# A change to a kernel

A Trainium2 kernel in raw Bass. Each change is traced through the code before it is run; then its result is given, and at the end why.

## The inputs

The reference program's inputs, by name, type and shape:

~~~text
L0_attn_x: float32 [2, 1024, 128]
L0_attn_wq: float32 [16, 64, 128]
L0_attn_wk: float32 [16, 64, 128]
L0_attn_wv: float32 [16, 64, 128]
L0_attn_wo: float32 [128, 1024]
L0_ffn_Wqkv: float32 [6, 128, 3072]
L0_ffn_q_scale: float32 [6, 64]
L0_ffn_k_scale: float32 [6, 64]
L0_ffn_Wo: float32 [6, 1024, 128]
L0_ffn_ln_g: float32 [6, 128]
L0_ffn_ln_b: float32 [6, 128]
L0_ffn_W1: float32 [6, 128, 682]
L0_ffn_b1: float32 [6, 682]
L0_ffn_W2: float32 [6, 341, 128]
L0_ffn_b2: float32 [6, 128]
L1_attn_norm_w: float32 [128]
L1_attn_Wq: float32 [128, 1024]
L1_attn_Wkv: float32 [128, 2048]
L1_attn_Wo: float32 [1024, 128]
L1_attn_q_gamma: float32 [16, 64]
L1_attn_k_gamma: float32 [16, 64]
L1_ffn_router_w: float32 [16, 128]
L1_ffn_bias: float32 [16]
L1_ffn_gate_w: float32 [16, 128, 128]
L1_ffn_up_w: float32 [16, 128, 128]
L1_ffn_down_w: float32 [16, 128, 128]
L1_ffn_sh_gate_w: float32 [128, 256]
L1_ffn_sh_up_w: float32 [128, 256]
L1_ffn_sh_down_w: float32 [256, 128]
~~~

## The kernel

This version passes the check below. Parts that the changes do not touch are left out, as marked.

~~~python
from contextlib import ExitStack
import numpy as np
import concourse.bass as bass
from concourse import mybir
from concourse.alu_op_type import AluOpType as ALU
F32 = mybir.dt.float32
F32R = mybir.dt.float32r
BF16 = mybir.dt.bfloat16
ACT = mybir.ActivationFunctionType
AX = mybir.AxisListType
P = 128
B, S, D = 2, 1024, 128
N = B * S
NT = N // P
# ... lines 15 to 20 left out
NF = len(FFN_PARTS)
CH = 512
NCH = N // CH
E, F = 16, 128
NE = E + 2
GROUPS, TOP_GROUPS, TOP_K, ROUTE_SCALE = 4, 2, 4, 2.5
LN_EPS = 1e-5
RMS_EPS = float(np.finfo(np.float32).eps)
# ... lines 29 to 32 left out
START = 4
def spread(ap, axis, n):
    a = ap.unsqueeze(axis)
    shape = list(a.shape)
    shape[axis] = n
    return a.broadcast_to(shape)
class Chain:
    def __init__(self, engine, sem, start=0):
        self.engine, self.sem, self.start, self.count = engine, sem, start, 0
    def link(self, instruction):
        instruction.then_inc(self.sem, 1)
        self.count += 1
        self.engine.wait_ge(self.sem, self.start + self.count)
# ... lines 46 to 65 left out
def norm_statistics(nc, dve, link, x, stats, mv, count):
    for t in range(count):
        last = nc.vector.bn_stats(stats[:, t, :], x[:, t, :])
    link(last)
    for t in range(count):
        last = nc.vector.bn_aggr(mv[:, t, :], stats[:, t, :])
    link(last)
def load_and_norm(nc, m, d):
    HT = NT // 2
    with ExitStack() as ctx:
# ... lines 76 to 116 left out
        def _(dve):
            chain = Chain(dve, dchain)
            def statistics(h):
                half = slice(h * HT, (h + 1) * HT)
                norm_statistics(nc, dve, chain.link, m.x[:, half, :], stats[:, half, :], mv[:, half, :], HT)
                nc.vector.tensor_scalar(veps[:, half], mv[:, half, 1], LN_EPS, None, ALU.add).then_inc(veps_ready, 1)
# ... lines 123 to 126 left out
            for t in range(NT):
                if t % HT == 0:
                    dve.wait_ge(rstd_ready, t // HT + 1)
                nc.vector.tensor_scalar(xn[:, t, :], m.x[:, t, :], mv[:, t, 0:1], rstd[:, t:t + 1],
                                        ALU.subtract, ALU.mult).then_inc(xn_ready, 1)
# ... lines 132 to 152 left out
def causal_attention(nc, m, d):
# ... lines 154 to 156 left out
    owner = [o for n in groups_of for o in {1: "d", 2: "ad", 3: "add", 4: "adad"}[n]]
# ... lines 158 to 167 left out
    with ExitStack() as ctx:
# ... lines 169 to 189 left out
        names = ("s_ps max_done least_done diff_done exp_done factor_done sum_done scale_done norm_done "
                 "t_ps ev_act ev_dve pv_ps ot_ready pm_ps pm_out zeroed cleared rot_done").split()
        (s_ps, max_done, least_done, diff_done, exp_done, factor_done, sum_done, scale_done,
# ... lines 193 to 227 left out
        def _(pe):
            def scores(g, i, c):
# ... lines 230 to 233 left out
                elif c == 0 and qi == 4:
# ... lines 235 to 293 left out
            for g in range(0, PAIRS):
                for i in range(UNITS):
# ... lines 296 to 301 left out
                    elif qi in (5, 6, 7):
# ... lines 303 to 336 left out
        def _(act):
# ... lines 338 to 348 left out
            def exponentials(g, i, c):
# ... lines 350 to 353 left out
                for e in range(2):
                    nc.scalar.activation(prob[:, i % 4, e, c * CH:c * CH + n], psS[:, s % 2, e, 0:n], ACT.Exp,
                                         bias=nmax[:, i % 2, c, e:e + 1], accum_out=rsum[:, i % 2, c, e:e + 1])\
                        .then_inc(exp_done, 1)
            def factors(g, i):
                act.wait_ge(diff_done, START + g * LARGE + large(i) + 1)
                nc.scalar.activation(factor[:, i % 2, :, :], diff[:, i % 2, :, :], ACT.Exp).then_inc(factor_done, 1)
# ... lines 361 to 380 left out
            for g in range(0, PAIRS):
                for i in range(UNITS):
# ... lines 383 to 386 left out
                    elif qi in (2, 4):
                        queries_out(use(g, i) - 1, 1 - half, qi // 4)
                    elif qi == 7:
# ... lines 390 to 407 left out
        def _(pool):
            def normalise(g, i, c):
                n = width(i, c)
                pool.wait_ge(scale_done, START + g * UNITS + i + 1)
                nc.gpsimd.tensor_tensor(prob[:, i % 4, :, c * CH:c * CH + n], prob[:, i % 4, :, c * CH:c * CH + n],
                                        spread(scale[:, i % 2, c, :], 2, n), ALU.mult).then_inc(norm_done, 1)
# ... lines 414 to 426 left out
            nc.gpsimd.tensor_tensor(m.rot[:, :, :, :], m.rot_base[:, :, :, :], spread(m.rot_scale[:, :, :], 1, S // P),
                                    ALU.mult).then_inc(rot_done, 1)
# ... lines 429 to 433 left out
        def _(dve):
# ... lines 435 to 438 left out
            def add_out(n, k):
                dve.wait_ge(pm_ps, n + 1)
                cols = slice(k % 4 * CH, (k % 4 + 1) * CH)
                v.tensor_tensor(m.branchT[:, cols], m.branchT[:, cols], psM[:, :], ALU.add).then_inc(pm_out, 1)
            def maximum(g, i, c):
                s, n = chunk(i, c), width(i, c)
                dve.wait_ge(s_ps, START + g * NCK + s + 1)
                v.tensor_reduce(nmax[:, i % 2, c, :], psS[:, s % 2, :, 0:n], AX.X, ALU.max, negate=True).then_inc(max_done, 1)
                if c == 1:
# ... lines 448 to 452 left out
                    v.tensor_tensor(diff[:, i % 2, :, :], spread(least[:, i % 2, :], 1, 2), nmax[:, i % 2, :, :],
                                    ALU.subtract).then_inc(diff_done, 1)
            def scales(g, i):
                dve.wait_ge(exp_done, START + g * 2 * NCK + 2 * chunk(i + 1))
                dve.wait_ge(norm_done, START + g * NCK + chunk(i - 1))
                if chunks_of[i] == 1:
                    v.reciprocal(scale[:, i % 2, 0, :], rsum[:, i % 2, 0, :]).then_inc(scale_done, 1)
                    return
                u = START + g * 3 * LARGE + 3 * large(i)
                dve.wait_ge(factor_done, START + g * LARGE + large(i) + 1)
                v.tensor_tensor(parts[:, i % 2, :, :], factor[:, i % 2, :, :], rsum[:, i % 2, :, :], ALU.mult)\
                    .then_inc(sum_done, 1)
                dve.wait_ge(sum_done, u + 1)
                v.tensor_tensor(total[:, i % 2, :], parts[:, i % 2, 0, :], parts[:, i % 2, 1, :], ALU.add).then_inc(sum_done, 1)
                dve.wait_ge(sum_done, u + 2)
                v.reciprocal(rinv[:, i % 2, :], total[:, i % 2, :]).then_inc(sum_done, 1)
                dve.wait_ge(sum_done, u + 3)
                v.tensor_tensor(scale[:, i % 2, :, :], factor[:, i % 2, :, :], spread(rinv[:, i % 2, :], 1, 2), ALU.mult)\
# ... lines 471 to 482 left out
            for g in range(0, PAIRS):
                for i in range(UNITS):
# ... lines 485 to 487 left out
                    elif qi in (3, 6):
# ... lines 489 to 538 left out
def windowed_layers(nc, m, d):
# ... lines 540 to 543 left out
    with ExitStack() as ctx:
# ... lines 545 to 809 left out
        def _(act):
# ... lines 811 to 859 left out
            def ffn_normalise(layer, n):
                act.wait_ge(fshift_done, chunk(layer, n // 4 - 1) + 1)
                for t in range(T4):
                    last = nc.scalar.activation(fx[:, t, :], fx[:, t, :], ACT.Identity, scale=rstd[:, t:t + 1],
                                                bias=shift[:, t:t + 1])
                last.then_inc(fx_ready, 1)
            def ffn_back(region, layer, n):
                act.wait_ge(ffn_in, START + (layer + 1) * 48)
                act.wait_ge(tr_ps, turns.number(region, layer, n, "B", "all"))
                nc.scalar.activation(fxT[:, :], psC[:, turns.bank(region, n, "B"), :], ACT.Identity, scale=ln_g, bias=ln_b)\
                    .then_inc(tr_act, 1)
            def gelu(region, layer, n, i):
                f0, width = FFN_PARTS[i]
                act.wait_ge(tr_ps, turns.number(region, layer, n, f"G{i}", "all"))
                nc.scalar.activation(hid[0:width, i, :], psC[0:width, turns.bank(region, n, f"G{i}"), :], ACT.Gelu,
                                     bias=cols[0:width, 3 + NF + i:4 + NF + i]).then_inc(tr_act, 1)
# ... lines 876 to 941 left out
        def _(dve):
# ... lines 943 to 946 left out
            def rotate(layer, n, what, part):
# ... lines 948 to 951 left out
                if part == "cos":
# ... lines 953 to 957 left out
                cos = spread(table[:, a, :], 1, H)
                sin = spread(table[:, a + 1, :].rearrange("p (c f) -> p c f", c=2), 1, H)
                if part == "cos":
                    nc.vector.tensor_tensor(t1[:, x, :].rearrange("p (h f) -> p h f", f=DH),
                                            src.rearrange("p h c f -> p h (c f)"), cos, ALU.mult)
                else:
                    nc.vector.tensor_tensor(t2[:, x, :].rearrange("p (h c f) -> p h c f", c=2, f=DH // 2),
                                            src[:, :, ::-1, :], sin, ALU.mult).then_inc(rot_done, 1)
            def norms(layer, n, what):
                x = "kq".index(what)
                dve.wait_ge(pchain, START + 6 * (tile(layer, n) - START) + (-3, -1)[x])
                dve.wait_ge(sq_done, START + 2 * (tile(layer, n) - START) + x + 1)
                nc.vector.tensor_reduce(ss[:, x, :], sq[:, x, :].rearrange("p (h f) -> p h f", f=DH), AX.X, ALU.add)\
                    .then_inc(ss_done, 1)
            def subtract_maximum(region, layer, n):
                dve.wait_ge(s_ps, tile(layer, n) + 1)
                scores = psD[:, :].rearrange("p (h j) -> p h j", j=2 * WIN)
                nc.vector.tensor_reduce(mx[:, :], scores, AX.X, ALU.max).then_inc(max_done, 1)
# ... lines 976 to 978 left out
                nc.vector.tensor_tensor(prob[:, :, :, :].rearrange("p h e j -> p e h j"),
                                        psD[:, :].rearrange("p (e h j) -> p e h j", e=2, j=2 * WIN),
                                        spread(mx[:, :].rearrange("p (e h) -> p e h", e=2), 3, 2 * WIN),
                                        ALU.subtract).then_inc(sub_done, 1)
            def row_sums(layer, n):
                dve.wait_ge(exp_done, tile(layer, n) + 1)
                nc.vector.tensor_reduce(rs[:, :].rearrange("p (e h) -> p h e", e=2), prob[:, :, :, :], AX.X, ALU.add)\
                    .then_inc(sums_done, 1)
                dve.wait_ge(sums_done, tile(layer, n) + 1)
                nc.vector.reciprocal(rr[:, :], rs[:, :]).then_inc(sum_done, 1)
            def weighted(region, layer, n):
                dve.wait_ge(sum_done, tile(layer, n) + 1)
                dve.wait_ge(o_ps, tile(layer, n) + 3)
                nc.vector.tensor_tensor(o[:, :, :, :].rearrange("p h e f -> p e h f"),
                                        psD[:, :].rearrange("p (e h f) -> p e h f", e=2, f=DH),
                                        spread(rr[:, :].rearrange("p (e h) -> p e h", e=2), 3, DH),
                                        ALU.mult).then_inc(norm_done, 1)
            def residual(region, layer, n):
# ... lines 997 to 1001 left out
                nc.vector.tensor_tensor(m.xb[:, c], m.xa[:, c], psC[:, bank, 0:P], ALU.add)\
                    .then_inc(tr_dve, 1)
            def ffn_statistics(region, layer, n):
# ... lines 1005 to 1016 left out
                nc.vector.tensor_tensor(veps[:, :], veps[:, :], mv[:, :, 1], ALU.add).then_inc(fstat_done, 1)
            def ffn_offsets(layer, n):
                dve.wait_ge(frstd_done, chunk(layer, n // 4 - 1) + 1)
                nc.vector.scalar_tensor_tensor(out=shift[:, :], in0=mv[:, :, 0], scalar=-1.0, in1=rstd[:, :],
                                               op0=ALU.mult, op1=ALU.mult).then_inc(fshift_done, 1)
            def gated(region, layer, n, i):
# ... lines 1023 to 1025 left out
                nc.vector.scalar_tensor_tensor(out=hid[0:width, i, :], in0=psC[0:width, turns.bank(region, n, f"U{i}"), :],
                                               scalar=cols[0:width, 3 + i:4 + i], in1=hid[0:width, i, :],
                                               op0=ALU.add, op1=ALU.mult).then_inc(tr_dve, 1)
            def ffn_out(region, layer, n):
# ... lines 1030 to 1033 left out
                nc.vector.scalar_tensor_tensor(out=m.xa[:, a:a + CH], in0=psC[:, turns.bank(region, n, "Y"), :], scalar=b2,
                                               in1=m.xb[:, a:a + CH], op0=ALU.add, op1=ALU.add).then_inc(tr_dve, 1)
            def slot(region, layer, n, project_next=True, scores_next=True, ffn=True, attend=True):
# ... lines 1037 to 1046 left out
                if project_next:
                    rotate(layer, n + 2, "k", "cos")
                    rotate(layer, n + 2, "k", "sin")
                    norms(layer, n + 2, "k")
# ... lines 1051 to 1059 left out
                if project_next:
                    norms(layer, n + 2, "q")
# ... lines 1062 to 1074 left out
            for n in range(2):
                for what in "kq":
                    norms(0, n, what)
# ... lines 1078 to 1089 left out
        def _(pool):
            def chain(layer, n):
                return START + 4 + 6 * (tile(layer, n) - START + 1)
            def add(layer, n, what):
                x = "kq".index(what)
                pool.wait_ge(rot_done, START + 2 * (tile(layer, n) - START) + x + 1)
                nc.gpsimd.tensor_tensor(t1[:, x, :], t1[:, x, :], t2[:, x, :], ALU.add).then_inc(pchain, 1)
            def clamp(layer, n, what):
                x = "kq".index(what)
                pool.wait_ge(ss_done, START + 2 * (tile(layer, n) - START) + x + 1)
                nc.gpsimd.tensor_tensor(idle[:, :], m.minus_half[:, 0:1], m.minus_half[:, 0:1], ALU.add)
# ... lines 1101 to 1105 left out
            def normed(layer, n, what, count):
                x, u = "kq".index(what), n % 2
                pool.wait_ge(pchain, count)
                nc.gpsimd.tensor_tensor(hat[:, u, 1 - x, :].rearrange("p (hp e f) -> p e hp f", e=2, f=DH),
                                        t1[:, x, :].rearrange("p (e hp f) -> p e hp f", e=2, f=DH),
                                        spread(rn[:, x, :].rearrange("p (e hp) -> p e hp", e=2), 3, DH),
                                        ALU.mult).then_inc(khat_done, 1)
# ... lines 1113 to 1120 left out
            def table(layer, place):
                pool.wait_ge(scale_in, START + 16 * layer)
                pool.wait_ge(rot_done, START + 2 * (layer * NT - NT + place + 8) + 2)
                nc.gpsimd.tensor_tensor(m.rot[:, place, :, :], m.rot_base[:, place, :, :], m.rot_scale[:, :, :], ALU.mult)\
                    .then_inc(table_done, 1)
            def slot(region, layer, n, project_next=True, scores_next=True, ffn=True, shifted=True):
                f = n % 4 if ffn else None
                count = chain(layer, n)
# ... lines 1129 to 1133 left out
                if scores_next:
                    add(layer, n + 1, "q")
# ... lines 1136 to 1139 left out
                if project_next:
                    add(layer, n + 2, "k")
# ... lines 1142 to 1155 left out
            add(0, 0, "k")
# ... lines 1157 to 1168 left out
def second_norm(nc, m, d):
    with ExitStack() as ctx:
# ... lines 1171 to 1179 left out
        router_w = sb("router_w", [D, E])
# ... lines 1181 to 1183 left out
        psL = ps("psL", [P, NT, E])
# ... lines 1185 to 1191 left out
        def _(sp):
# ... lines 1193 to 1197 left out
            sp.dma_start(m.r_bias[:, :], d["router_bias"].partition_broadcast(P)).then_inc(m.bias_in, 16)
# ... lines 1199 to 1222 left out
        @block.scalar
        def _(act):
            act.wait_ge(offset_done, 1)
            for t in range(NT):
                nc.scalar.activation(xn[:, t, :], m.x[:, t, :], ACT.Identity, scale=scale[:, 0, t:t + 1],
                                     bias=offset[:, t:t + 1]).then_inc(xn_ready, 1)
            act.wait_ge(in_, 32)
            for c in range(NCH):
                act.wait_ge(r_ps, c + 1)
                nc.scalar.activation(m.xrT[:, c * CH:(c + 1) * CH], psN[:, c % 2, :], ACT.Copy, scale=norm_w[:, 0:1])\
                    .then_inc(r_ready, 1)
            act.wait_ge(logits_ps, 1)
            nc.scalar.activation(m.r_score[:, :, :], psL[:, :, :], ACT.Sigmoid).then_inc(score_done, 1)
        @block.gpsimd
        def _(pool):
            pool.wait_ge(stat_done, 2)
            nc.gpsimd.tensor_tensor(scale[:, 0, :], least[:, 0, :], m.minus_half[:, 0:NT], ALU.pow).then_inc(pow_done, 1)
            pool.wait_ge(pow_done, 1)
            nc.gpsimd.tensor_tensor(offset[:, :], negative[:, :], scale[:, 0, :], ALU.mult).then_inc(offset_done, 1)
            nc.gpsimd.tensor_tensor(scale[:, 1, :], least[:, 1, :], m.minus_half[:, 0:NT], ALU.pow).then_inc(pow_done, 1)
        @block.vector
        def _(dve):
            chain = Chain(dve, dchain)
            v = nc.vector
            for c in range(NCH):
                first = c * CH + c * CH // S + 1
                v.tensor_tensor(m.branchT[:, c * CH:(c + 1) * CH], m.branchT[:, c * CH:(c + 1) * CH],
                                m.xa[:, first:first + CH], ALU.add).then_inc(dchain, 1)
            chain.count = NCH
            for c in range(NCH):
                dve.wait_ge(x_ps, T4 * (c + 1))
                tiles = slice(T4 * c, T4 * (c + 1))
                last = v.tensor_tensor(m.x[:, tiles, :], m.x[:, tiles, :],
                                       psX[:, c, :].rearrange("p (t f) -> p t f", f=D), ALU.add)
            chain.link(last)
            norm_statistics(nc, dve, chain.link, m.x, stats, mv, NT)
            v.tensor_scalar(negative[:, :], mv[:, :, 0], -1.0, None, ALU.mult).then_inc(stat_done, 1)
            chain.link(v.tensor_scalar(least[:, 0, :], mv[:, :, 1], LN_EPS, None, ALU.add))
            v.scalar_tensor_tensor(out=least[:, 1, :], in0=least[:, 0, :], scalar=RMS_EPS, in1=mv[:, :, 1],
                                   op0=ALU.mult, op1=ALU.add).then_inc(stat_done, 1)
            dve.wait_ge(pow_done, 2)
            for t in range(NT):
                v.tensor_scalar(xr[:, t, :], m.x[:, t, :], mv[:, t, 0:1], scale[:, 1, t:t + 1],
                                ALU.subtract, ALU.mult).then_inc(xr_ready, 1)
# ... lines 1267 to 1278 stand in the diff
                v.tensor_tensor(beats[:, :, i, 0:i], x[:, :, 0:i], x[:, :, i:i + 1].broadcast_to([P, NT, i]),
                                ALU.is_ge)
# ... lines 1281 to 1316 stand in the diff
    KP = TB // 2
    SLOTS = B * 2 * KP
    HALF = SLOTS // B
    UNITS = 4
    USES, FIRST = 14, 10
    with ExitStack() as ctx:
        sb, ps, sem = tensors(ctx, nc, "c_")
        gamma, w, wo = m.c_gamma, m.c_w, m.c_wo
        factor = sb("factor", [P, PAIRS + 1, 2])
        fac = sb("fac", [P, 2])
        qk = sb("qk", [P, NT, 2 * P])
        V = sb("V", [P, NT, P])
        sq = sb("sq", [P, 4, 2 * P])
        hat = sb("hat", [P, 2, 4, 2 * P])
        ss = sb("ss", [P, 2, 4, 4])
        rn = sb("rn", [P, 2, 4, 4])
        Q = sb("Q", [P, N])
        K = sb("K", [P, N])
        prob = sb("prob", [P, 2, 2, 2, QW])
        pairs = sb("pairs", [P, 2, 2, QW])
        acc = sb("acc", [P, 2, 2, QW])
        heads = sb("heads", [P, QW])
        rec = sb("rec", [P, QW])
        OT = sb("OT", [P, QW])
        psS = ps("psS", [P, 2, 2, QW])
        psO = ps("psO", [P, QW])
        psP = ps("psP", [P, 2, BANK])
        names = ("s_ps tanh_done exp_done pv_ps pair_done sum_done heads_done pp_ps pp_out sq_done "
                 "red_done ss_done rn_done hat_done ot_ready factor_done cleared rchain").split()
        (s_ps, tanh_done, exp_done, pv_ps, pair_done, sum_done, heads_done, pp_ps, pp_out, sq_done,
         red_done, ss_done, rn_done, hat_done, ot_ready, factor_done, cleared, rchain) = sems = [sem(name) for name in names]
        g_in, w_in, wo_in = m.g_in, m.w_in, m.c_wo_in
        start_semaphores(nc, "c", sems + [g_in, w_in, wo_in])
        block = ctx.enter_context(nc.Block())
        def use(g, i, u):
            return START + FIRST + g * B * USES + i // HALF * USES + u
        def unit(g, v):
            return START + g * UNITS + v
        @block.sync
        def _(sp):
            for u, done in enumerate((m.e_in_even, m.e_in_odd)):
                sp.dma_start(m.e_w_gu[:, u, :, :], d["e_gate_up"][u]).then_inc(done, 16)
                sp.dma_start(m.e_w_down[:, u, :], d["e_down"][u]).then_inc(done, 16)
            for g in range(0, PAIRS):
                sp.wait_ge(pp_ps, use(g, 0, 8))
# ... lines 1362 to 1369 left out
        def _(pe):
            def scores(g, i):
                b, qh, kp = i // HALF % B, i // KP % 2, i % KP
                pe.wait_ge(tanh_done, START + g * SLOTS + i)
                if i % HALF == 0:
                    pe.wait_ge(pp_out, use(g, i, 0) - 3)
                elif i % HALF == 2:
                    pe.wait_ge(pp_out, use(g, i, 0) - 1)
# ... lines 1378 to 1395 left out
            def bank(n):
                pe.wait_ge(pp_out, n - 1)
# ... lines 1398 to 1411 left out
            def transposes(n, u, groups, i, x):
                bank(n)
                pe.wait_ge(hat_done, groups)
# ... lines 1415 to 1443 left out
            pe.wait_ge(pp_out, START + 8)
# ... lines 1445 to 1447 left out
            for g in range(0, PAIRS):
                for i in range(SLOTS):
                    half, p = i // HALF, i % HALF
                    b = 1 - half
                    groups = START + 2 + g * 4 + 2 * half
                    scores(g, i + 1)
                    if p == 0:
                        if half == 1:
                            pe.wait_ge(w_in, START + (g + 2) * 16)
                        queries_keys(use(g, i, 0), 0, b, 0)
                    elif p == 1:
                        key_sums(use(g, i, 2), 2, g, 2 * half)
                    elif p == 2:
                        queries_keys(use(g, i, 4), 4, b, 3)
                    elif p == 3:
                        values_in(use(g, i, 6), 6, b, 1)
                    elif p == 4:
                        transposes(use(g, i, 8), 8, groups + 1, 0, 1)
                    elif p == 5:
                        key_sums(use(g, i, 9), 9, g, 2 * half + 1)
                    elif p == 6:
                        transposes(use(g, i, 11), 11, groups + 2, 1, 1)
                    elif p == 7:
                        transposes(use(g, i, 12), 12, groups + 2, 1, 0)
                    values(g, i)
                    if p == 0:
                        queries_keys(use(g, i, 1), 1, b, 1)
                    elif p == 1:
                        queries_keys(use(g, i, 3), 3, b, 2)
                    elif p == 2:
                        values_in(use(g, i, 5), 5, b, 0)
                    elif p == 3:
                        project_out(use(g, i, 7), 7, g, 2 * half)
                    elif p == 5:
                        transposes(use(g, i, 10), 10, groups + 1, 0, 0)
                    elif p == 7:
                        project_out(use(g, i, 13), 13, g, 2 * half + 1)
            key_sums(use(PAIRS, 0, 0), 0, PAIRS, 0)
            project_out(use(PAIRS, 0, 1), 1, PAIRS, 0)
        @block.scalar
        def _(act):
            for t2 in range(4):
                act.wait_ge(pp_ps, START + t2 + 1)
                nc.scalar.activation(qk[:, 2 * t2:2 * t2 + 2, :], psP[:, t2 % 2, :].rearrange("p (t f) -> p t f", f=2 * P),
                                     ACT.Copy).then_inc(pp_out, 1)
            for i in range(2):
# ... lines 1494 to 1507 stand in the diff
                    nc.scalar.activation(prob[:, i % 2, :, :, :], psS[:, :, :, :], ACT.Tanh, scale=1.0 / SOFTCLAMP)\
                        .then_inc(tanh_done, 1)
                    act.wait_ge(tanh_done, START + g * SLOTS + i + 1)
                    nc.scalar.activation(prob[:, i % 2, :, :, :], prob[:, i % 2, :, :, :], ACT.Exp,
                                         scale=SOFTCLAMP * DH ** -0.5).then_inc(exp_done, 1)
        @block.gpsimd
        def _(pool):
            def squares(landed, b, i, groups):
                pool.wait_ge(pp_out, landed)
                tiles = slice(b * TB + 4 * i, b * TB + 4 * i + 4)
                pool.wait_ge(red_done, groups)
                nc.gpsimd.tensor_tensor(sq[:, :, :], qk[:, tiles, :], qk[:, tiles, :], ALU.mult).then_inc(sq_done, 1)
            def norms(i, groups):
                pool.wait_ge(ss_done, groups + 1)
                nc.gpsimd.tensor_tensor(rn[:, i, :, :], ss[:, i, :, :],
                                        m.minus_half[:, 0:16].rearrange("p (t h) -> p t h", h=4), ALU.pow)\
                    .then_inc(rn_done, 1)
            def normed(b, i, groups, read):
                tiles = slice(b * TB + 4 * i, b * TB + 4 * i + 4)
                pool.wait_ge(rn_done, groups + 1)
                pool.wait_ge(pp_ps, read)
                nc.gpsimd.tensor_tensor(hat[:, i, :, :].rearrange("p t (h f) -> p t h f", f=DH),
                                        qk[:, tiles, :].rearrange("p t (h f) -> p t h f", f=DH),
                                        spread(rn[:, i, :, :], 3, DH), ALU.mult).then_inc(hat_done, 1)
            def divide(reciprocal, projected):
                pool.wait_ge(pp_out, reciprocal + 1)
                pool.wait_ge(pp_ps, projected)
                nc.gpsimd.tensor_tensor(OT[:, :], heads[:, :], rec[:, :], ALU.mult).then_inc(ot_ready, 1)
            def add_keys(g, i):
                pool.wait_ge(pair_done, START + g * SLOTS + i + 1)
                adds = START + (KP - 1) * (g * UNITS + i // KP) + i % KP
                pool.wait_ge(sum_done, adds - 1)
                a = acc[:, i // KP % 2, :, :]
                nc.gpsimd.tensor_tensor(a, a, pairs[:, i % 2, :, :], ALU.add).then_inc(sum_done, 1)
            nc.gpsimd.memset(acc[:, 1, :, :], 1.0).then_inc(cleared, 1)
            nc.gpsimd.memset(heads[:, :], 0.0).then_inc(cleared, 1)
            for i in range(2):
                squares(START + 2 * i + 2, 0, i, START + i)
                norms(i, START + i)
                normed(0, i, START + i, START)
            pool.wait_ge(cleared, START + 2)
            for g in range(0, PAIRS):
                for half in range(B):
                    b = 1 - half
                    i = half * HALF
                    groups = START + 2 + g * 4 + 2 * half
                    squares(use(g, i, 2), b, 0, groups)
                    norms(0, groups)
                    divide(use(g, i, 2), use(g, i, 0) - 1)
                    add_keys(g, i + 1)
                    normed(b, 0, groups, use(g, i, 0) - 1)
                    squares(use(g, i, 5), b, 1, groups + 1)
                    add_keys(g, i + 2)
                    norms(1, groups + 1)
                    add_keys(g, i + 3)
                    normed(b, 1, groups + 1, use(g, i, 0) - 1)
# ... lines 1564 to 1569 left out
        def _(dve):
            v = nc.vector
            def queries_keys(n, u, b, t2):
                dve.wait_ge(pp_ps, n + 1)
                t = b * TB + 2 * t2
                v.tensor_copy(qk[:, t:t + 2, :], psP[:, u % 2, :].rearrange("p (t f) -> p t f", f=2 * P))\
                    .then_inc(pp_out, 1)
            def values_in(n, u, b, i):
                dve.wait_ge(pp_ps, n + 1)
                t = b * TB + 4 * i
                v.tensor_copy(V[:, t:t + 4, :], psP[:, u % 2, :].rearrange("p (t f) -> p t f", f=P)).then_inc(pp_out, 1)
            def heads_out(n, u, b, i, x):
                dve.wait_ge(pp_ps, n + 1)
                cols = slice(b * S + i * CH, b * S + (i + 1) * CH)
                v.tensor_scalar((Q, K)[x][:, cols], psP[:, u % 2, :], fac[:, x:x + 1], None, ALU.mult)\
                    .then_inc(pp_out, 1)
            def norms(i, groups):
                dve.wait_ge(sq_done, groups + 1)
                dve.wait_ge(rn_done, groups - 1)
                v.tensor_reduce(ss[:, i, :, :], sq[:, :, :].rearrange("p t (h f) -> p t h f", f=DH), AX.X, ALU.add)\
                    .then_inc(red_done, 1)
                dve.wait_ge(red_done, groups + 1)
                v.tensor_scalar(ss[:, i, :, :], ss[:, i, :, :], 1e-24, None, ALU.max).then_inc(ss_done, 1)
            def unit_out(g, n):
                dve.wait_ge(pv_ps, START + g * SLOTS + KP * (n + 1))
                dve.wait_ge(ot_ready, unit(g, n) + 1)
                v.tensor_copy(heads[:, :], psO[:, :]).then_inc(heads_done, 1)
            def add_pair(g, i):
                dve.wait_ge(exp_done, START + g * SLOTS + i + 1)
                kp, u = i % KP, START + (KP - 1) * (g * UNITS + i // KP)
                if kp == 0:
                    out = acc[:, i // KP % 2, :, :]
                else:
                    out = pairs[:, i % 2, :, :]
                    dve.wait_ge(sum_done, u + 1 if kp == 3 else u)
                v.tensor_tensor(out, prob[:, i % 2, 0, :, :], prob[:, i % 2, 1, :, :], ALU.add).then_inc(pair_done, 1)
            def reciprocals(n, u, g, l):
                dve.wait_ge(pp_ps, n + 1)
                dve.wait_ge(ot_ready, unit(g, l))
                v.reciprocal(rec[:, :], psP[:, u % 2, :]).then_inc(pp_out, 1)
            def add_out(n, u, l):
                dve.wait_ge(pp_ps, n + 1)
                tiles = slice((l - 1) % UNITS * 4, (l - 1) % UNITS * 4 + 4)
                v.tensor_tensor(m.x[:, tiles, :], m.x[:, tiles, :], psP[:, u % 2, :].rearrange("p (t f) -> p t f", f=D),
                                ALU.add).then_inc(pp_out, 1)
            dve.wait_ge(g_in, START + 16)
# ... lines 1616 to 1626 stand in the diff
                    i = half * HALF
                    groups = START + 2 + g * 4 + 2 * half
                    if half == 1:
                        dve.wait_ge(pp_out, use(g, i, 0))
                        v.tensor_copy(fac[:, :], factor[:, bass.ds(g + 1, 1), :].rearrange("p g x -> p (g x)"))\
                            .then_inc(factor_done, 1)
                    queries_keys(use(g, i, 0), 0, b, 0)
                    add_pair(g, i)
                    queries_keys(use(g, i, 1), 1, b, 1)
# ... lines 1636 to 1641 stand in the diff
                    values_in(use(g, i, 5), 5, b, 0)
                    values_in(use(g, i, 6), 6, b, 1)
                    norms(1, groups + 1)
                    add_pair(g, i + 3)
                    unit_out(g, 2 * half)
                    add_out(use(g, i, 7), 7, 2 * half)
                    if half == 1:
# ... lines 1649 to 1654 stand in the diff
                    heads_out(use(g, i, 11), 11, b, 1, 1)
                    add_pair(g, i + 6)
                    heads_out(use(g, i, 12), 12, b, 1, 0)
                    add_pair(g, i + 7)
                    unit_out(g, 2 * half + 1)
                    add_out(use(g, i, 13), 13, 2 * half + 1)
            reciprocals(use(PAIRS, 0, 0), 0, PAIRS, 0)
            add_out(use(PAIRS, 0, 1), 1, 0)
def experts(nc, m, d, out):
    with ExitStack() as ctx:
        sb, ps, sem = tensors(ctx, nc, "e_")
        x_hi = sb("x_hi", [D, N], F32R)
        x_lo = sb("x_lo", [D, N], F32R)
        w_gu, w_down = m.e_w_gu, m.e_w_down
        w_hi = sb("w_hi", [D, 2, 2, F], F32R)
        w_lo = sb("w_lo", [D, 2, 2, F], F32R)
        weight = sb("weight", [P, 2, NT])
        sg = sb("sg", [F, 2, CH])
        hT = sb("hT", [F, 2, CH])
        psG = ps("psG", [P, 2, BANK])
        psU = ps("psU", [P, 2, BANK])
        psY = ps("psY", [P, 2, BANK])
        names = "x_upper x_split w_upper w_split gu_ps silu_done h_done y_ps y_done weight_done out_done".split()
        (x_upper, x_split, w_upper, w_split, gu_ps, silu_done, h_done, y_ps, y_done, weight_done,
         out_done) = sems = [sem(name) for name in names]
        w_in = (m.e_in_even, m.e_in_odd)
        start_semaphores(nc, "e", sems + list(w_in))
        block = ctx.enter_context(nc.Block())
        PER = 2 * NCH
        @block.sync
        def _(sp):
            def load(i, u):
                e = 2 * i + u
                sp.dma_start(w_gu[:, u, :, :], d["e_gate_up"][bass.ds(e, 1)].rearrange("e d x f -> (e d) x f"))\
                    .then_inc(w_in[u], 16)
                sp.dma_start(w_down[:, u, :], d["e_down"][bass.ds(e, 1)].rearrange("e f d -> (e f) d"))\
                    .then_inc(w_in[u], 16)
            for i in range(1, NE // 2):
                for u in range(2):
                    sp.wait_ge(y_ps, START + PER * i + NCH * (u - 1))
                    load(i, u)
            rows = out.rearrange("(t p) d -> p t d", p=P)
            for c in range(NCH):
                sp.wait_ge(y_done, START + (NE - 1) * NCH + c + 1)
                sp.dma_start(rows[:, 4 * c:4 * c + 4, :], m.x[:, 4 * c:4 * c + 4, :]).then_inc(out_done, 16)
            sp.wait_ge(out_done, START + NCH * 16)
        @block.tensor
        def _(pe):
# ... lines 1703 to 1722 left out
            for i in range(0, NE // 2):
# ... lines 1724 to 1729 left out
        def _(act):
# ... lines 1731 to 1747 left out
            for i in range(0, NE // 2 - 1):
                two_experts(i, False)
            two_experts(NE // 2 - 1, True)
        @block.gpsimd
        def _(pool):
# ... lines 1753 to 1756 left out
            for i in range(0, NE // 2):
# ... lines 1758 to 1760 left out
        def _(dve):
            v = nc.vector
            def add(i, c):
                dve.wait_ge(y_ps, START + PER * i + c + 1)
                for t in range(4):
                    tile = (c % NCH) * 4 + t
                    last = v.scalar_tensor_tensor(out=m.x[:, tile, :], in0=psY[:, c % 2, t * P:(t + 1) * P],
                                                  scalar=weight[:, c // NCH, tile:tile + 1], in1=m.x[:, tile, :],
                                                  op0=ALU.mult, op1=ALU.add)
# ... lines 1770 to 1774 left out
            for i in range(0, NE // 2):
                dve.wait_ge(y_done, START + PER * i)
                for u in range(2):
                    v.tensor_copy(weight[:, u, :], m.combine[:, bass.ds(2 * i + u, 1), :].rearrange("p e t -> p (e t)"))\
                        .then_inc(weight_done, 1)
                dve.wait_ge(weight_done, START + 2 * i + 2)
                for c in range(PER):
# ... lines 1782 to 1784 left out
                    v.tensor_tensor(hT[:, c % 2, :], psU[:, c % 2, :], sg[:, c % 2, :], ALU.mult).then_inc(h_done, 1)
                    if c >= 1:
                        add(i, c - 1)
                add(i, PER - 1)
def persistent(ctx, nc):
# ... lines 1790 to 1806 left out
    m.combine = sb("combine", [P, NE, NT])
# ... lines 1808 to 1818 left out
    half = np.arange(0, DH, 2, dtype=np.float32)
# ... lines 1820 to 1885 left out
def routing_memory(ctx, nc, m):
    sb, _, sem = tensors(ctx, nc, "r_")
    m.r_bias = sb("bias", [P, E])
    m.r_score = sb("score", [P, NT, E])
    m.r_s = sb("s", [P, NT, E])
    m.r_pair_max = sb("pair_max", [P, NT * GROUPS, 2])
    m.r_pair_min = sb("pair_min", [P, NT * GROUPS, 2])
    m.r_top = sb("top", [P, NT * GROUPS])
    m.r_second = sb("second", [P, NT * GROUPS])
    m.r_gscore = sb("gscore", [P, NT, GROUPS])
    m.r_above = sb("above", [P, NT * E * E])
    m.r_rank = sb("rank", [P, NT * E])
    m.r_gsel = sb("gsel", [P, NT, GROUPS])
    m.r_gout = sb("gout", [P, NT, GROUPS])
    m.r_masked = sb("masked", [P, NT, E])
    m.r_wsum = sb("wsum", [P, NT])
    m.bias_in = sem("bias_in")
# ... lines 1903 to 1940 left out
~~~

## The check

Each version is built for the chip and then run in the instruction-level simulator with its race detector on. The run must end, and the outputs must be finite and agree with the reference within bounds. A version can fail by a data race, a semaphore race, a deadlock, NaN or inf, wrong values, a read of memory that it has not written, or a refusal by the build. The simulator fills memory that was never written with NaN and refuses most reads of bytes that still belong to an earlier tile.

## Change 1, to the kernel above

~~~diff
--- before.py
+++ after.py
@@ -1267,12 +1267,12 @@
             for c in range(NCH):
                 dve.wait_ge(n_ps, c + 1)
                 v.tensor_copy(m.xnT[:, c * CH:(c + 1) * CH], psX[:, c, :]).then_inc(n_ready, 1)
-def routing(nc, m, dve, chain):
+def routing(nc, m, dve, chain, part):
     v = nc.vector
     score, s, bias, masked, gsel, gout, rank, above, wsum = (
         m.r_score, m.r_s, m.r_bias, m.r_masked, m.r_gsel, m.r_gout, m.r_rank, m.r_above, m.r_wsum)
     pair_max, pair_min, top, second, gscore = m.r_pair_max, m.r_pair_min, m.r_top, m.r_second, m.r_gscore
-    def ranks(x, n):
+    def compare(x, n):
         beats = above[:, 0:NT * n * n].rearrange("p (t i j) -> p t i j", i=n, j=n)
         for i in range(n):
             if i > 0:
@@ -1281,36 +1281,44 @@
             last = v.tensor_tensor(beats[:, :, i, i:n], x[:, :, i:n],
                                    x[:, :, i:i + 1].broadcast_to([P, NT, n - i]), ALU.is_gt)
         chain.link(last)
+    def ranks(n):
+        beats = above[:, 0:NT * n * n].rearrange("p (t i j) -> p t i j", i=n, j=n)
         chain.link(v.tensor_reduce(rank[:, 0:NT * n].rearrange("p (t i) -> p t i", i=n), beats, AX.X, ALU.add))
-    chain.link(v.tensor_tensor(s[:, :, :], score[:, :, :], spread(bias[:, :], 1, NT), ALU.add))
-    by_pair = s[:, :, :].rearrange("p t (g c a) -> p (t g) c a", g=GROUPS, a=2)
-    v.tensor_tensor(pair_max[:, :, :], by_pair[:, :, :, 0], by_pair[:, :, :, 1], ALU.max)
-    chain.link(v.tensor_tensor(pair_min[:, :, :], by_pair[:, :, :, 0], by_pair[:, :, :, 1], ALU.min))
-    v.tensor_tensor(top[:, :], pair_max[:, :, 0], pair_max[:, :, 1], ALU.max)
-    v.tensor_tensor(second[:, :], pair_max[:, :, 0], pair_max[:, :, 1], ALU.min)
-    chain.link(v.tensor_tensor(pair_min[:, :, 0], pair_min[:, :, 0], pair_min[:, :, 1], ALU.max))
-    chain.link(v.tensor_tensor(second[:, :], second[:, :], pair_min[:, :, 0], ALU.max))
-    chain.link(v.tensor_tensor(gscore[:, :, :].rearrange("p t g -> p (t g)"), top[:, :], second[:, :], ALU.add))
-    ranks(gscore[:, :, :], GROUPS)
-    rank_g = rank[:, 0:NT * GROUPS].rearrange("p (t i) -> p t i", i=GROUPS)
-    chain.link(v.tensor_scalar(gsel[:, :, :], rank_g, float(TOP_GROUPS), None, ALU.is_lt))
-    chain.link(v.tensor_scalar(gout[:, :, :], gsel[:, :, :], -1.0, None, ALU.add))
-    by_group = masked[:, :, :].rearrange("p t (g c) -> p (t g) c", g=GROUPS)
-    flat = gsel[:, :, :].rearrange("p t g -> p (t g)"), gout[:, :, :].rearrange("p t g -> p (t g)")
-    chain.link(v.tensor_tensor(by_group, s[:, :, :].rearrange("p t (g c) -> p (t g) c", g=GROUPS),
-                               spread(flat[0], 2, E // GROUPS), ALU.mult))
-    chain.link(v.tensor_tensor(by_group, by_group, spread(flat[1], 2, E // GROUPS), ALU.add))
-    ranks(masked[:, :, :], E)
-    chain.link(v.tensor_scalar(masked[:, :, :], rank[:, :].rearrange("p (t i) -> p t i", i=E), float(TOP_K),
-                               None, ALU.is_lt))
-    chain.link(v.tensor_tensor(masked[:, :, :], masked[:, :, :], score[:, :, :], ALU.mult))
-    chain.link(v.tensor_reduce(wsum[:, :], masked[:, :, :], AX.X, ALU.add))
-    chain.link(v.tensor_scalar(wsum[:, :], wsum[:, :], 1e-20, None, ALU.add))
-    chain.link(v.reciprocal(wsum[:, :], wsum[:, :]))
-    chain.link(v.tensor_scalar(wsum[:, :], wsum[:, :], ROUTE_SCALE, None, ALU.mult))
-    v.tensor_tensor(m.combine[:, 0:E, :].rearrange("p e t -> p t e"), masked[:, :, :],
-                    spread(wsum[:, :], 2, E), ALU.mult)
-    v.memset(m.combine[:, E:NE, :], 1.0)
+    if part == "groups":
+        chain.link(v.tensor_tensor(s[:, :, :], score[:, :, :], spread(bias[:, :], 1, NT), ALU.add))
+        by_pair = s[:, :, :].rearrange("p t (g c a) -> p (t g) c a", g=GROUPS, a=2)
+        v.tensor_tensor(pair_max[:, :, :], by_pair[:, :, :, 0], by_pair[:, :, :, 1], ALU.max)
+        chain.link(v.tensor_tensor(pair_min[:, :, :], by_pair[:, :, :, 0], by_pair[:, :, :, 1], ALU.min))
+        v.tensor_tensor(top[:, :], pair_max[:, :, 0], pair_max[:, :, 1], ALU.max)
+        v.tensor_tensor(second[:, :], pair_max[:, :, 0], pair_max[:, :, 1], ALU.min)
+        chain.link(v.tensor_tensor(pair_min[:, :, 0], pair_min[:, :, 0], pair_min[:, :, 1], ALU.max))
+        chain.link(v.tensor_tensor(second[:, :], second[:, :], pair_min[:, :, 0], ALU.max))
+        chain.link(v.tensor_tensor(gscore[:, :, :].rearrange("p t g -> p (t g)"), top[:, :], second[:, :], ALU.add))
+        compare(gscore[:, :, :], GROUPS)
+        ranks(GROUPS)
+        rank_g = rank[:, 0:NT * GROUPS].rearrange("p (t i) -> p t i", i=GROUPS)
+        chain.link(v.tensor_scalar(gsel[:, :, :], rank_g, float(TOP_GROUPS), None, ALU.is_lt))
+        chain.link(v.tensor_scalar(gout[:, :, :], gsel[:, :, :], -1.0, None, ALU.add))
+        by_group = masked[:, :, :].rearrange("p t (g c) -> p (t g) c", g=GROUPS)
+        flat = gsel[:, :, :].rearrange("p t g -> p (t g)"), gout[:, :, :].rearrange("p t g -> p (t g)")
+        chain.link(v.tensor_tensor(by_group, s[:, :, :].rearrange("p t (g c) -> p (t g) c", g=GROUPS),
+                                   spread(flat[0], 2, E // GROUPS), ALU.mult))
+        chain.link(v.tensor_tensor(by_group, by_group, spread(flat[1], 2, E // GROUPS), ALU.add))
+    elif part == "compared":
+        compare(masked[:, :, :], E)
+    elif part == "ranks":
+        ranks(E)
+    else:
+        chain.link(v.tensor_scalar(masked[:, :, :], rank[:, :].rearrange("p (t i) -> p t i", i=E), float(TOP_K),
+                                   None, ALU.is_lt))
+        chain.link(v.tensor_tensor(masked[:, :, :], masked[:, :, :], score[:, :, :], ALU.mult))
+        chain.link(v.tensor_reduce(wsum[:, :], masked[:, :, :], AX.X, ALU.add))
+        chain.link(v.tensor_scalar(wsum[:, :], wsum[:, :], 1e-20, None, ALU.add))
+        chain.link(v.reciprocal(wsum[:, :], wsum[:, :]))
+        chain.link(v.tensor_scalar(wsum[:, :], wsum[:, :], ROUTE_SCALE, None, ALU.mult))
+        v.tensor_tensor(m.combine[:, 0:E, :].rearrange("p e t -> p t e"), masked[:, :, :],
+                        spread(wsum[:, :], 2, E), ALU.mult)
+        v.memset(m.combine[:, E:NE, :], 1.0)
 def capped_attention(nc, m, d):
     TB = S // P
     QW = S // 2
@@ -1494,14 +1502,17 @@
                 act.wait_ge(pp_ps, START + 5 + i)
                 nc.scalar.activation(V[:, 4 * i:4 * i + 4, :], psP[:, i, :].rearrange("p (t f) -> p t f", f=P), ACT.Copy)\
                     .then_inc(pp_out, 1)
-            act.wait_ge(factor_done, START + 2)
-            for i in range(2):
+            def first_heads(i):
                 for j, x in enumerate((1, 0)):
                     act.wait_ge(pp_ps, START + 7 + 2 * i + j)
                     nc.scalar.activation((Q, K)[x][:, i * CH:(i + 1) * CH], psP[:, j, :], ACT.Copy, scale=fac[:, x:x + 1])\
                         .then_inc(pp_out, 1)
+            act.wait_ge(factor_done, START + 2)
+            first_heads(0)
             for g in range(0, PAIRS):
                 for i in range(SLOTS):
+                    if (g, i) == (0, 1):
+                        first_heads(1)
                     act.wait_ge(s_ps, START + g * SLOTS + i + 1)
                     act.wait_ge(pv_ps, START + g * SLOTS + i - 1)
                     act.wait_ge(pair_done, START + g * SLOTS + i - 1)
@@ -1616,11 +1627,14 @@
             v.tensor_scalar(factor[:, :, :], gamma[:, :, :], 1.0, DH ** 0.5, ALU.add, ALU.mult).then_inc(factor_done, 1)
             dve.wait_ge(factor_done, START + 1)
             v.tensor_copy(fac[:, :], factor[:, 0, :]).then_inc(factor_done, 1)
-            for i in range(2):
-                norms(i, START + i)
+            chain = Chain(dve, rchain, START)
+            norms(0, START)
+            dve.wait_ge(m.bias_in, 16)
+            routing(nc, m, dve, chain, "groups")
+            norms(1, START + 1)
+            routing(nc, m, dve, chain, "compared")
             dve.wait_ge(factor_done, START + 2)
-            dve.wait_ge(m.bias_in, 16)
-            routing(nc, m, dve, Chain(dve, rchain, START))
+            dve.wait_ge(pp_out, START + FIRST)
             for g in range(0, PAIRS):
                 for half in range(B):
                     b = 1 - half
@@ -1636,6 +1650,8 @@
                     norms(0, groups)
                     reciprocals(use(g, i, 2), 2, g, 2 * half)
                     add_pair(g, i + 1)
+                    if (g, half) == (0, 0):
+                        routing(nc, m, dve, chain, "ranks")
                     queries_keys(use(g, i, 3), 3, b, 2)
                     queries_keys(use(g, i, 4), 4, b, 3)
                     add_pair(g, i + 2)
@@ -1649,6 +1665,8 @@
                         dve.wait_ge(factor_done, START + g + 3)
                     heads_out(use(g, i, 8), 8, b, 0, 1)
                     add_pair(g, i + 4)
+                    if (g, half) == (0, 0):
+                        routing(nc, m, dve, chain, "weights")
                     reciprocals(use(g, i, 9), 9, g, 2 * half + 1)
                     add_pair(g, i + 5)
                     heads_out(use(g, i, 10), 10, b, 0, 0)
~~~

### Trace

1. The hunks, in order.
 a. `routing` gains `part`. `ranks(x, n)` splits into `compare(x, n)`, which writes `above`, and `ranks(n)`, which reduces `above` into `rank`. The body splits into "groups", "compared", "ranks" and the rest ("weights").
 b. ACT: the four first head copies become `first_heads(0)` before the loop and `first_heads(1)` at the start of slot (0, 1). They touch `psP`, `Q`, `K`, `fac`, `pp_out`.
 c. DVE prologue: `norms(0)`, groups, `norms(1)`, compared, then a new wait `pp_out >= START + FIRST`. One `Chain` on `rchain` is shared by the parts.
 d. DVE (0, 0): "ranks" after `add_pair(g, i + 1)`.
 e. DVE (0, 0): "weights" after `add_pair(g, i + 4)`.

2. Routing names per call. "groups" defines `by_pair`, `rank_g`, `by_group`, `flat` and uses them only there. "compared" uses `masked` and `above`. "ranks" uses `above` and `rank`. The last part uses `rank`, `masked`, `score`, `wsum`, all bound at the top of the function, and `m.combine`. Each call defines `compare` and `ranks` anew over the same buffers, and each `beats` has the extent NT·n·n. No name is missing.

3. Routing data order. The old sequence was compare(GROUPS), reduce, gsel, gout, masked, compare(E), reduce, weights. The new calls keep that order on DVE. Does each read follow its write with a wait? The Trainium skill, in its VectorE page, warns that a same-engine read after a write needs a semaphore. "groups" ends with `chain.link` on the final `masked` write. `compare` ends in `chain.link(last)`, and since the DVE queue is FIFO, that last write closes the earlier comparisons as it did inside the old function. `ranks` links its reduce before "weights" reads `rank`. Between the parts run norms, copies, pair sums, a reciprocal and `add_out`, none of which writes an `r_` buffer. The group reduce leaves NT·4 words in `rank`; `gsel` consumes them before `ranks(16)` overwrites them. The data is sound.

4. `rchain` numbering. The old call built `Chain(dve, rchain, START)` once. The new one is built once too and passed to four calls, so `count` runs on and every wait is START + count. The loop is a Python `range`, and `(g, half) == (0, 0)` emits each part once. No printed line on another engine touches `rchain`.

5. Inputs of routing. `dve.wait_ge(m.bias_in, 16)` still precedes "groups"; `score` was written in `second_norm`. "weights" ends with an unlinked `combine` write and memset, as before; its reader in `experts` is another block, and much DVE work now follows, including linked waits. Nothing printed in this block reads `combine`.

6. Prologue on DVE and Pool. `norms(0, START)` needs `sq_done` START+1. Pool's squares for i=1 wait for `red_done` START+1, given by `norms(0)`. `norms(1, START+1)` waits for `sq_done` START+2 and `rn_done` START; Pool issues its squares, norms and normed steps without waiting for routing. The intervening "groups" only waits on its own chain and the bias. No cycle arises.

7. `pp_out` totals. ACT gives START+4 from `qk`, START+6 from `V`, START+8 from `first_heads(0)` (K0, then Q0), START+10 from `first_heads(1)` (K1, then Q1). FIRST is 10, so the constant agrees. DVE's first increment is `queries_keys(use(0,0,0))`, number START+11.

8. Could a DVE increment be counted as one of ACT's? Formerly `scores(0, 1)` waited for `tanh_done >= START+1`, and that tanh followed all four copies, so `queries_keys` came later. Now the first tanh precedes `first_heads(1)`, and PE's `bank(START+10)` only asks for START+9, leaving the tenth copy loose. The new DVE line `dve.wait_ge(pp_out, START + FIRST)` stands before every loop increment, so START+9 and START+10 can be met only by ACT. That closes the question.

9. Readers of K1 and Q1. `scores(0, 1)` uses kp=1 and qh=0. Is its K already there? The `i % HALF == 2` branch waits `use(0,2,0) - 1` = START+9, which is exactly K1, so kp 0 and 1 belong to K0. The matmul lines are left out, but this wait fits columns 0 to 511 for them. `scores(0, 0)` and `scores(0, 1)` come after PE's `wait_ge(pp_out, START + 8)`, which is K0 and Q0. `scores(0, 4)` needs Q1; by then PE has passed `bank(use(0,0,1))`, which is `pp_out >= START+10`. ACT's writes of columns 512 to 1023 therefore overlap no reader.

10. `psP` banks. The head copies read banks 0, 1, 0, 1. `queries_keys` u=0 writes bank 0 after START+9, when K1's copy has left bank 0. u=1 writes bank 1 after START+10, when Q1's copy has left bank 1. The PSUM page's bank collision rule is met. ACT's tanh reads `psS`, a separate tensor.

11. Does moving `first_heads(1)` make a cycle? ACT slot 0 waits `s_ps` START+1, `pv_ps` START−1 and `pair_done` START−1; the last two hold at once. Scores 0 need START+8, given by `first_heads(0)`. `first_heads(1)` waits `pp_ps` START+9 and START+10, the third and fourth transposes, whose banks need START+7 and START+8 and whose `hat_done` START+2 comes from Pool. PE lines 1415 to 1443 and 1445 to 1447 are left out; the printed `wait_ge(pp_out, START + 8)` sits before the last of them and asks nothing of the moved copies. Loop trip 0 on PE then issues `scores(0, 1)` on tanh 0, and `bank(START+10)` on K1. ACT slot 1 waits `s_ps` START+2, already issued, and `pair_done` START. DVE passes START+10 and reaches `add_pair(0, 0)`, which feeds slot 2. Nothing circles.

12. `fac` lifetime. `first_heads(1)` reads `fac` after `factor_done` START+2. DVE rewrites it only at half 1 after `pp_out >= use(0,8,0)` = START+24. Ordered.

13. Mid and late trips. "ranks" sits before `queries_keys` u=3 and "weights" before `reciprocals` u=9; both merely delay DVE, and wait only on `rchain`. At the last trip, g = PAIRS−1, no part is emitted and the waits are unchanged. All moved operands are SBUF or PSUM inputs already used by those engines, and no buffer is added.

14. Weighing. The riskiest change is the late ACT copy of K1 and Q1 beside DVE's increments on `pp_out`; the new wait for START + FIRST and PE's START+9 and START+10 waits close it. The residual doubt is the hidden PE order in lines 1415 to 1447. The forecast is a pass.

Verdict before the run: it passes the check (chance of passing: 88 in 100).

### Result

The version passed the check. It also gave the right result on a Trainium2 chip.

## Why change 1 passed

A near version failed with a semaphore race:

~~~text
SemaphoreRace: DVE (I-44541) increments semaphore 202:c_pp_out from 14 to 15 and is not ordered after PE (I-40567)'s wait for it >= 14, which can be met by Activation (I-43016) (incremented it to 14) and also by this update: on hardware the wait may pass after either.
~~~

From that version to this one (the hunks that bear on the fault; 4 others are left out):

~~~diff
--- before.py
+++ after.py
@@ -1620,9 +1628,12 @@
             dve.wait_ge(factor_done, START + 1)
             v.tensor_copy(fac[:, :], factor[:, 0, :]).then_inc(factor_done, 1)
-            for i in range(2):
-                norms(i, START + i)
+            chain = Chain(dve, rchain, START)
+            norms(0, START)
+            dve.wait_ge(m.bias_in, 16)
+            routing(nc, m, dve, chain, "groups")
+            norms(1, START + 1)
+            routing(nc, m, dve, chain, "compared")
             dve.wait_ge(factor_done, START + 2)
-            dve.wait_ge(m.bias_in, 16)
-            routing(nc, m, dve, Chain(dve, rchain, START))
+            dve.wait_ge(pp_out, START + FIRST)
             for g in range(0, PAIRS):
                 for half in range(B):
~~~

The delicate place is `pp_out` around START + 10 = 14. Because `first_heads(1)` now runs after the first tanh, ACT's tenth increment, 13 to 14 (the Q1 copy), no longer precedes `scores(0, 1)`. PE's `bank(use(0, 0, 0))` waits only for START + 9 = 13, so the first in-loop projection can finish while the Q1 copy is still due. DVE's `queries_keys(use(g, i, 0), 0, b, 0)` would then be free to increment `pp_out`.

In this version `dve.wait_ge(pp_out, START + FIRST)` stands before every DVE increment of `pp_out`, so the first ten increments are ACT's alone. It does not block: `first_heads(1)` runs in slot 1 before any wait that needs a pair sum from DVE.

The near version lacked that line. Its hunk begins at line 1620 with a line that stands at 1617 in the kernel before the change; the three extra lines match the three that the ACT hunk adds, so it already had the late copies. Its message names Activation's increment to 14, DVE's from 14 to 15, and PE's wait for >= 14, likely `bank(use(0, 0, 1))`: an unordered DVE increment could stand in for the Q1 copy. In the kernel before the change, tanh 0 followed all four copies and `scores(0, 1)` waited for that tanh, which ordered them. The rule, that a wait must not be satisfiable by different unordered increments, comes from the message.

The trace in hindsight. The forecast was right. Step 8 decided it: it found that `bank(START+10)` asks only for START+9 = 13, leaves the tenth copy loose, and is closed by the new DVE wait.

Step 6 is false in "Pool issues its squares, norms and normed steps without waiting for routing": for i = 1, Pool's `norms` waits for `ss_done` >= START + 2, which DVE's `norms(1, START + 1)` gives after the "groups" part. No cycle follows, since that part waits on nothing from Pool.

Steps 9 and 11 rested partly on left-out PE lines; the passing run settles that order for the simulator, and the chip run gave the right result.

To carry over. When increments of a shared counting semaphore are moved later on one engine, check that the next engine's increment is still ordered after the moved increments or after the waits that count them, since a PE wait one count short does not order the last moved increment.
